# A change to a kernel

A Trainium2 kernel in raw Bass for eight cores. Each change is traced through the code before it is run; then its result is given, and at the end why.

## The kernel

This version passes the check below. Parts that the changes do not touch are left out, as marked.

~~~python
from contextlib import ExitStack
import concourse.bass as bass
from concourse import mybir
P = 128
F32 = mybir.dt.float32
F32R = mybir.dt.float32r
ALU = mybir.AluOpType
ACT = mybir.ActivationFunctionType
CORES = 8
EPS = 1e-5
C, I, F, O = range(4)
COLUMN_OF_GATE = {I: 0, F: 1, O: 2, C: 3}
def at_least(eng, sem, value):
    if value > 0:
        eng.wait_ge(sem, value)
def basis_columns(D):
    half = D // 2
    spans = [(0, half + 2)] * (half // P) + [(0, D)] + [(half, D)] * (half // P - 1)
    starts = [sum(b - a for a, b in spans[:r]) for r in range(len(spans) + 1)]
    return spans, starts
def build(nc, x, w, u, gate_bias, spectrum, spectrum_edge, basis_hi, basis_lo, ffn_bias, blocks_of, out):
    T, B, D = x.shape
    H = u.shape[0]
    KC = D // P
    HALF = D // 2
    assert B == P and D == H == 512 and KC == 4
    SPANS, STARTS = basis_columns(D)
    def gates_of(t):
        return [C, I, O] if t == 0 else [C, I, F, O]
    X_ORDER = [(0, C), (1, C), (0, I), (1, I), (0, O), (1, O), (1, F)]
    X_ORDER += [(t, g) for t in range(2, T) for g in gates_of(t)]
    def x_count(t, g):
        return X_ORDER.index((t, g)) + 1
    def h_count(t, g):
        return 4 * (t - 1) + g + 1
    def last_x_part(t):
        return max(x_count(t, g) for g in gates_of(t))
    def bank_of(t, g):
        return {C: F, I: Y_BANK, O: X2_BANK}[g] if t == 0 else g
    def read_before(t, g):
        if t < 2:
            return (C, 1) if (t, g) == (1, F) else None
        return g, t - 1 if g == F else t
    def seed_count(t, g):
        assert t > 0
        return t
    W_GATES = [C, I, O, F]
    U_GATES = [C, I, F, O]
    WEIGHTS = [("w", g) for g in W_GATES] + [("u", g) for g in U_GATES]
    def pieces(load):
        if load == WEIGHTS[0]:
            return [slice(k, k + 1) for k in range(KC)]
        return [slice(0, 2), slice(2, 4)]
    def split_count(load, piece):
        return sum(len(pieces(l)) for l in WEIGHTS[:WEIGHTS.index(load)]) + piece + 1
    ALL_SPLIT = split_count(WEIGHTS[-1], len(pieces(WEIGHTS[-1])) - 1)
    LATE = 5
    EARLY_Y = 3
    H_BANK, X_BANK, X2_BANK, Y_BANK = 4, 5, 6, 7
    with ExitStack() as ctx:
        def sb(name, shape, dt=F32, where=ctx):
            return where.enter_context(nc.sbuf_tensor(name, shape, dt))
        def sem(name):
            return ctx.enter_context(nc.semaphore(name))
        def raw_and_rounded(name, shape, where=ctx):
            with ExitStack() as loading_raw:
                raw = sb(name + "_raw", shape, F32, loading_raw)
            return raw, sb(name, shape, F32R, where)
        psum = ctx.enter_context(nc.psum_tensor("psum", [P, 8, 512], F32))
        SPREAD_ORDER = (C, I, O, F)
        SPREAD_BANK = {C: F, I: Y_BANK, O: X2_BANK, F: H_BANK}
        M_BANKS = (X_BANK, X2_BANK, Y_BANK, H_BANK)
# ... lines 73 to 75 left out
        def statistics(name):
            return (sb(name + "_bn", [P, T, 6]), sb(name + "_mv", [P, T, 2]), sb(name + "_ve", [P, T, 1]),
                    sb(name + "_rstd", [P, T, 1]))
# ... lines 79 to 82 left out
        y_offset = sb("y_offset", [P, T, 2])
        X_FIRST, X2_RING, Y_RING = 4, 3, 2
        x_tile = sb("x_tile", [P, X_FIRST, D])
        left_hi = [sb(f"left_hi{i}", [P, KC, P], F32R) for i in range(2)]
        left_lo = [sb(f"left_lo{i}", [P, KC, P], F32R) for i in range(2)]
        gate_io = sb("gate_io", [P, H])
        gate_c = sb("gate_c", [P, H])
        gate_f = sb("gate_f", [P, H])
        c_state = sb("c_state", [P, H])
        h_tile = sb("h_tile", [P, H])
        blank_hi = left_lo[1]
        xn = sb("xn", [P, D])
        bias_all = sb("bias_all", [P, 4, H])
        with ExitStack() as loading:
            bias_row = sb("bias_row", [4, H], F32, loading)
            bias_hi = sb("bias_hi", [4, H], F32R, loading)
            bias_lo = sb("bias_lo", [4, H], F32R, loading)
            pick = sb("pick", [4, 4, P], F32R, loading)
        with ExitStack() as folding_rows:
            stage = [sb(f"stage{r}", [P, KC, 512], F32, folding_rows) for r in range(2)]
            real_sum = sb("real_sum", [P, D], F32, folding_rows)
            edge = sb("edge", [P, 2, D], F32, folding_rows)
        with ExitStack() as making_g:
            g_hi = sb("g_hi", [P, KC, D], F32R, making_g)
            g_lo = [sb(f"g_lo{j}", [P, D], F32R, making_g) for j in range(KC)]
            m_sin = sb("m_sin", [P, 2, HALF], F32, making_g)
        xn2 = sb("xn2", [P, D])
        x2 = sb("x2", [P, D])
        x2_hi = [sb(f"x2_hi{i}", [P, KC, P], F32R) for i in range(X2_RING)]
        x2_lo = [sb(f"x2_lo{i}", [P, KC, P], F32R) for i in range(X2_RING)]
        y_tile = sb("y_tile", [P, Y_RING, D])
        ffn_bias_all = sb("ffn_bias_all", [P, D])
        x_late = sb("x_late", [P, D])
        with ExitStack() as transforming:
            t_hi_raw, t_hi = raw_and_rounded("t_hi", [P, STARTS[-1]], transforming)
            t_lo_raw, t_lo = raw_and_rounded("t_lo", [P, STARTS[-1]], transforming)
        x_after = sb("x_after", [P, T - X_FIRST - 1, D])
        sb("fill_after", [P, 2 * (STARTS[-1] + 4) - (T - X_FIRST - 1) * D])
        with ExitStack() as folding:
            f_hi = sb("f_hi", [P, KC, D], F32R, folding)
            f_raw, f_lo = raw_and_rounded("f_lo", [P, KC, D], folding)
        m_hi = sb("m_hi", [P, KC, D], F32R)
        m_raw, m_lo = raw_and_rounded("m_lo", [P, KC, D])
        w_hi, w_lo, w_raw = {}, {}, {}
        with ExitStack() as input_weights:
            w_hi[C] = sb("w_hi_c", [P, KC, H], F32R, input_weights)
            w_raw[C], w_lo[C] = raw_and_rounded("w_lo_c", [P, KC, H], input_weights)
# ... lines 130 to 147 left out
        BLOCK = 32
        NB = P // BLOCK
# ... lines 150 to 153 left out
        def blocks_in(kind, t):
            return {"x": gate_f, "h": gate_io, "x2": xn2}[kind]
        landing = {"x": xn, "h": gate_c, "x2": x2}
        def turns_before(kind, t):
            return len([s for s in range(t) if (kind, s) in turned_by_dma])
# ... lines 159 to 193 left out
        f_hi_ready = sem("f_hi_ready")
        f_lo_ready = sem("f_lo_ready")
        g_done = sem("g_done")
        g_hi_ready = sem("g_hi_ready")
        g_lo_ready = sem("g_lo_ready")
        m_done = sem("m_done")
        m_sin_ready = sem("m_sin_ready")
        m_unfolded = sem("m_unfolded")
        m_hi_ready = sem("m_hi_ready")
        m_lo_ready = sem("m_lo_ready")
        x_stat, h_stat, x1_stat, y_stat = (sem(n + "_stat") for n in ("x", "h", "x1", "y"))
        x_rstd_ready, h_rstd_ready, x1_rstd_ready, y_rstd_ready = (
            sem(n + "_rstd_ready") for n in ("x", "h", "x1", "y"))
# ... lines 207 to 225 left out
        h_turned = sem("h_turned")
        h_hi_ready = sem("h_hi_ready")
        h_lo_ready = sem("h_lo_ready")
        h_shift_ready = sem("h_shift_ready")
        x1_ready = sem("x1_ready")
        xn2_ready = sem("xn2_ready")
        x2_folded = sem("x2_folded")
        x2_turned = sem("x2_turned")
        x2_hi_ready = sem("x2_hi_ready")
        x2_lo_ready = sem("x2_lo_ready")
        y_done = sem("y_done")
        y_seeded = sem("y_seeded")
        y_offset_ready = sem("y_offset_ready")
# ... lines 239 to 248 left out
        HALVES = (slice(0, HALF), slice(HALF, D))
        LATE_BANKS = (Y_BANK, H_BANK, C, I)
        def y_banks(t):
            if t == T - 1:
                return list(zip((F, O), HALVES))
            return [(LATE_BANKS[max(0, t - (T - LATE))], slice(0, D))]
        WARM_PRODUCTS = 6
        G_ORDER = (2, 0, 1, 3)
        def m_count(bank):
            return G_ORDER.index(M_BANKS.index(bank)) + 1
        CHUNK_ORDER = [r for pair in range(KC // 2) for r in (pair, pair + KC // 2)]
        def wait_loaded(eng, load, piece):
            if load == WEIGHTS[0]:
                eng.wait_ge(first_loaded[piece], 16)
            else:
                eng.wait_ge(weight_loaded[load, piece], 16)
        def flat(tile):
            return tile[:].rearrange("p k n -> p (k n)")
        def out_engine(t):
            return "dve" if t == T - 4 else "pool"
        @block.sync
        def _(sp):
            def load_x(t):
                if t > X_FIRST:
                    sp.wait_ge(m_done, KC)
                sp.dma_start(x_at[t], x[t]).then_inc(x_loaded[t], 16)
            def write_blocks(kind, t):
                if (kind, t) in turned_by_dma:
                    sp.wait_ge(blocks_ready[kind], turns_before(kind, t) + 1)
                    sp.dma_start(blocks_of[kind, t], blocks_in(kind, t)[:]).then_inc(blocks_written[kind], 16)
            def read_blocks(kind, t):
                if (kind, t) in turned_by_dma:
                    sp.wait_ge(blocks_written[kind], 16 * (turns_before(kind, t) + 1))
                    source = blocks_of[kind, t].rearrange("(i c) (p e) -> p c i e", i=NB, p=NB)
                    place = landing[kind][:].rearrange("c (i e) -> c i e", i=NB)
                    for p in range(NB):
                        sp.dma_start(place[p * BLOCK:(p + 1) * BLOCK], source[p]).then_inc(landed[kind], 16)
            def load_piece(load, n):
                ks, place = pieces(load)[n], raw_of[load[0]][load[1]]
                source = (w if load[0] == "w" else u).rearrange("(k p) n -> p k n", p=P)
                column = COLUMN_OF_GATE[load[1]] * H
                loaded = first_loaded[n] if load == WEIGHTS[0] else weight_loaded[load, n]
                sp.dma_start(place[:, ks, :], source[:, ks, column:column + H]).then_inc(loaded, 16)
            def load(load):
                for n in range(len(pieces(load))):
                    load_piece(load, n)
            def load_spectrum(r):
                sp.wait_ge(bias_spread, len(SPREAD_ORDER))
                sp.dma_start(stage[r][:], spectrum[r]).then_inc(spectrum_loaded[r], 16)
            def store(t):
                engine = out_engine(t)
                sp.wait_ge(out_ready[engine], len([s for s in range(t + 1) if out_engine(s) == engine]))
                sp.dma_start(out[t], y_at[t]).then_inc(out_stored[t], 16)
# ... lines 302 to 311 left out
            load_spectrum(0)
            sp.dma_start(edge[0:1], spectrum_edge).then_inc(edge_loaded, 16)
            load_spectrum(1)
            sp.dma_start(t_hi_raw[:], basis_hi).then_inc(basis_hi_loaded, 16)
# ... lines 316 to 358 left out
        def _(pe):
            def turn(bank, tile, turned):
                for k in range(KC):
                    mm = pe.transpose(psum[:, bank, k * P:(k + 1) * P], tile[:, k * P:(k + 1) * P], ident[:])
                mm.then_inc(turned, 1)
            def turn_first_x():
                pe.wait_ge(xn_ready, 1)
                for bank, half, turned in zip((X_BANK, X2_BANK), HALVES, (first_half_turned, x_turned)):
                    for k in range(KC // 2):
                        mm = pe.transpose(psum[:, bank, k * P:(k + 1) * P], xn[:, half][:, k * P:(k + 1) * P], ident[:])
                    mm.then_inc(turned, 1)
            def turn_x(t):
                pe.wait_ge(xn_ready, t + 1)
                at_least(pe, x_lo_ready, t)
                turn(X_BANK, xn, x_turned)
            def turn_x2(t):
                pe.wait_ge(x2_folded, 3 * (t + 1))
                at_least(pe, x2_lo_ready, t)
                turn(X2_BANK, x2, x2_turned)
            def piece_with(load, k):
                return next(n for n, ks in enumerate(pieces(load)) if ks.start <= k < ks.stop)
            def wait_split(load, k):
                pe.wait_ge(split_lo, split_count(load, piece_with(load, k)))
            def wait_split_hi(load, k):
                pe.wait_ge(split_hi, split_count(load, piece_with(load, k)))
            def add_to(bank, left, right, last=False):
                return pe.matmul(bank, left, right, start=False, stop=last, skip_group_check=True)
            def x_part(t, g):
                load, bank = ("w", g), psum[:, bank_of(t, g), :]
                first_use = t == (1 if g == F else 0)
                hi, lo = (side[0 if t == 0 else 1] for side in (left_hi, left_lo))
                if t == 0:
                    pe.wait_ge(bias_ready, SPREAD_ORDER.index(g) + 1)
                else:
                    pe.wait_ge(seeded[bank_of(t, g)], seed_count(t, g))
# ... lines 394 to 406 left out
                mm.then_inc(x_done, 1)
            def c_products(t, k, last=False):
                bank = psum[:, bank_of(t, C), :]
                hi, lo = left_hi[t], left_lo[t]
# ... lines 411 to 416 left out
            def first_c_parts():
                pe.wait_ge(bias_ready, SPREAD_ORDER.index(C) + 1)
                pe.wait_ge(first_half_hi_ready, 1)
                pe.wait_ge(x_hi_ready, 1)
# ... lines 421 to 431 left out
                spread_bias(F)
                c_products(0, 3, last=True).then_inc(x_done, 1)
                c_products(1, 3, last=True).then_inc(x_done, 1)
            def h_part(t, g):
                load, bank = ("u", g), psum[:, g, :]
                hi, lo = left_hi[0], left_lo[0]
                pe.wait_ge(h_hi_ready, t)
                for k in range(KC):
                    if t == 1:
                        wait_split_hi(load, k)
                    add_to(bank, hi[:, k, :], u_hi[g][:, k, :])
                pe.wait_ge(h_lo_ready, t)
                for k in range(KC):
                    add_to(bank, lo[:, k, :], u_hi[g][:, k, :])
                for k in range(KC):
                    if t == 1:
                        wait_split(load, k)
                    mm = add_to(bank, hi[:, k, :], u_lo[g][:, k, :], last=k == KC - 1)
                mm.then_inc(gate_done, 1)
            def basis_products(bank, hi, lo, r, start, stop):
                (a, b), s = SPANS[r], STARTS[r]
                right_hi = t_hi[:, s:s + b - a]
                c = HALF if r == OPENING else a
                pe.matmul(bank[:, a:b], hi, right_hi, start=start, stop=False)
                pe.matmul(bank[:, c:b], hi, t_lo[:, s + c - a:s + b - a], start=False, stop=False)
                return pe.matmul(bank[:, a:b], lo, right_hi, start=False, stop=stop)
            OPENING = KC // 2
            def g_chunks(j, chunks):
                columns = slice(j * P, (j + 1) * P)
                for r in chunks:
                    pe.wait_ge(f_lo_ready, CHUNK_ORDER.index(r) + 1)
                    mm = basis_products(psum[:, M_BANKS[j], :], f_hi[:, r, columns], f_lo[:, r, columns], r,
                                        r == OPENING, r == KC - 1)
                return mm
            def m_chunks(d, chunks):
                columns = slice(d * P, (d + 1) * P)
                for r in chunks:
                    pe.wait_ge(g_lo_ready, max(G_ORDER.index(r), G_ORDER.index(d)) + 1)
                    mm = basis_products(psum[:, M_BANKS[d], :], g_hi[:, r, columns], g_lo[r][:, columns], r,
                                        r == OPENING, r == KC - 1)
                return mm
            def feed_forward(t):
                hi, lo = x2_hi_at[t], x2_lo_at[t]
                if t == 0:
                    pe.wait_ge(m_lo_ready, KC)
                pe.wait_ge(x2_hi_ready, t + 1)
                for n, (bank_index, columns) in enumerate(y_banks(t)):
                    pe.wait_ge(y_seeded, t + n + 1)
                    bank = psum[:, bank_index, columns]
                    for k in range(KC):
                        add_to(bank, hi[:, k, :], m_hi[:, k, columns])
                        add_to(bank, hi[:, k, :], m_lo[:, k, columns])
                    pe.wait_ge(x2_lo_ready, t + 1)
                    for k in range(KC):
                        mm = add_to(bank, lo[:, k, :], m_hi[:, k, columns], last=k == KC - 1)
                    mm.then_inc(y_done, 1)
            def blank_products(bank):
                return pe.matmul(psum[:, bank, :], blank_hi[:, 0, :], flat(blank_hi), start=True, stop=True)
            def fill(products, bank):
                for _ in range(products):
                    blank_products(bank)
            def spread_bias(g):
                bank, row = psum[:, SPREAD_BANK[g], :], pick[:, COLUMN_OF_GATE[g], :]
                pe.matmul(bank, row, bias_hi[:], start=True, stop=False)
                pe.matmul(bank, row, bias_lo[:], start=False, stop=True).then_inc(bias_spread, 1)
            def turn_h0():
                pe.wait_ge(h_ready, 1)
                pe.wait_ge(bias_ready, SPREAD_ORDER.index(F) + 1)
                turn(H_BANK, h_tile, h_turned)
            def make_g():
                pe.wait_ge(t_hi_ready, 1)
                pe.wait_ge(t_lo_ready, 1)
                for j in G_ORDER:
                    g_chunks(j, (OPENING, 0))
                for j in G_ORDER:
                    g_chunks(j, (1, KC - 1)).then_inc(g_done, 1)
            def make_m():
                for pair in (G_ORDER[:2], G_ORDER[2:]):
                    for d in pair:
                        m_chunks(d, (OPENING, 0))
                    for d in pair:
                        m_chunks(d, (1, KC - 1)).then_inc(m_done, 1)
# ... lines 514 to 554 left out
        def wait_turned(eng, kind, t):
            if (kind, t) in turned_by_dma:
                eng.wait_ge(landed[kind], NB * 16 * (turns_before(kind, t) + 1))
            else:
                turned = {"x": x_turned, "x2": x2_turned, "h": h_turned}[kind]
                eng.wait_ge(turned, len([s for s in range(t + 1) if (kind, s) not in turned_by_dma]))
        def operand_views(operand, kind, t):
# ... lines 562 to 567 left out
            return flat(operand), psum[:, bank, :]
        def lo_views(lo, hi, kind, t):
            lo_view, turned_view = operand_views(lo, kind, t)
            hi_view, _ = operand_views(hi, kind, t)
            return lo_view, turned_view, hi_view.bitcast(F32)
        @block.scalar
        def _(act):
            def weight_hi(load, piece):
                wait_loaded(act, load, piece)
                ks, (kind, g) = pieces(load)[piece], load
                act.copy(hi_of[kind][g][:, ks, :], raw_of[kind][g][:, ks, :]).then_inc(split_hi, 1)
            def weights_hi(load):
                for piece in range(len(pieces(load))):
                    weight_hi(load, piece)
            def first_x_hi():
                operand, turned = operand_views(left_hi[0], "x", 0)
                act.wait_ge(first_half_turned, 1)
                act.copy(operand[:, 0], turned[:, 0]).then_inc(first_half_hi_ready, 1)
                act.wait_ge(x_turned, 1)
                act.copy(operand[:, 1], turned[:, 1]).then_inc(x_hi_ready, 1)
            def x_hi(t):
                wait_turned(act, "x", t)
                if t >= 2:
                    act.wait_ge(x_done, last_x_part(t - 1))
                act.copy(*operand_views(left_hi[1], "x", t)).then_inc(x_hi_ready, 1)
            def h_hi(t):
                wait_turned(act, "h", t)
                if t == 0:
                    act.wait_ge(x_done, x_count(0, O))
                else:
                    act.wait_ge(gate_done, h_count(t, O))
                act.copy(*operand_views(left_hi[0], "h", t)).then_inc(h_hi_ready, 1)
            def gate(t, g):
                if t == 0:
# ... lines 602 to 616 left out
            def seed(t, g):
                if t < T:
                    if t == 1:
                        act.wait_ge(bias_ready, SPREAD_ORDER.index(g) + 1)
                    if read_before(t, g):
                        act.wait_ge(gate_read[read_before(t, g)[0]], read_before(t, g)[1])
                    else:
                        act.wait_ge(banks_opened, 1)
                    act.copy(psum[:, bank_of(t, g), :], bias_all[:, g, :]).then_inc(seeded[bank_of(t, g)], 1)
            def keep_bias(g):
                act.wait_ge(bias_spread, SPREAD_ORDER.index(g) + 1)
                act.copy(bias_all[:, g, :], psum[:, SPREAD_BANK[g], :]).then_inc(bias_ready, 1)
            def seed_y(t, n=0):
                bank, columns = y_banks(t)[n]
                if t == 0:
                    act.wait_ge(ffn_bias_loaded, 16)
                if t == 0 or bank == H_BANK:
                    act.wait_ge(m_unfolded, 3 * m_count(bank))
                    act.wait_ge(m_sin_ready, m_count(bank))
                elif bank == Y_BANK:
                    act.wait_ge(y_normed, t)
                else:
                    act.wait_ge(gate_read[bank], T - 1 if bank == F else T)
                act.copy(psum[:, bank, columns], ffn_bias_all[:, columns]).then_inc(y_seeded, 1)
            def tanh_c(t):
                act.wait_ge(c_ready, t + 1)
                act.activation(gate_c[:], c_state[:], ACT.Tanh).then_inc(tanh_c_ready, 1)
            def edge_row():
                act.wait_ge(edge_loaded, 16)
                act.wait_ge(rows_differed, 2)
                act.copy(stage[0][0:1, 1:3, :], edge[0:1]).then_inc(edge_placed, 1)
            def f_hi_part(n):
                act.wait_ge(cols_folded, 3 * (n + 1))
                act.copy(f_hi[:, CHUNK_ORDER[n], :], f_raw[:, CHUNK_ORDER[n], :]).then_inc(f_hi_ready, 1)
            def g_hi_part(j):
                act.wait_ge(g_done, G_ORDER.index(j) + 1)
                act.activation(g_hi[:, j, :], psum[:, M_BANKS[j], :], ACT.Copy, scale=1.0 / D
                               ).then_inc(g_hi_ready, 1)
            def m_sin_part(n):
                act.wait_ge(m_done, n + 1)
                at_least(act, m_unfolded, 3 * (n - 1))
                act.copy(m_sin[:, n % 2, :], psum[:, M_BANKS[G_ORDER[n]], HALF:D]).then_inc(m_sin_ready, 1)
            def m_hi_part(n):
                act.wait_ge(m_unfolded, 3 * (n + 1))
                act.copy(m_hi[:, G_ORDER[n], :], m_raw[:, G_ORDER[n], :]).then_inc(m_hi_ready, 1)
            def y_norm(t):
                act.wait_ge(y_offset_ready, 2 * (t + 1))
                if Y_RING <= t < T - LATE:
                    act.wait_ge(out_stored[t - Y_RING], 16)
                act.activation(y_at[t], psum[:, y_banks(t)[0][0], :], ACT.Identity,
                               bias=y_offset[:, t, 0:1], scale=y_offset[:, t, 1:2]).then_inc(y_normed, 1)
            def x1_unshift():
                t = T - 1
                act.wait_ge(xn2_ready, T)
                act.wait_ge(minus_shift_ready, 1)
                act.activation(x_at[t], x_at[t], ACT.Identity, bias=minus_shift[:]).then_inc(x1_unshifted, 1)
            def x2_hi_part(t):
                wait_turned(act, "x2", t)
                if X2_RING <= t < T - LATE_X2:
                    act.wait_ge(y_done, t - X2_RING + 1)
                act.copy(*operand_views(x2_hi_at[t], "x2", t)).then_inc(x2_hi_ready, 1)
            act.dma_start(bias_row[:], gate_bias.rearrange("(g n) -> g n", g=4)).then_inc(bias_loaded, 16)
            act.wait_ge(minus_half_ready, 1)
            act.activation(warm[:], minus_half[:], ACT.Sigmoid).then_inc(warm_ready, 1)
            act.wait_ge(bias_loaded, 16)
            act.copy(bias_hi[:], bias_row[:]).then_inc(bias_hi_ready, 1)
            keep_bias(C)
            first_x_hi()
# ... lines 685 to 710 left out
            for t in range(1, T):
# ... lines 712 to 744 left out
                if t == 1:
                    act.wait_ge(basis_hi_loaded, 16)
                    act.copy(t_hi[:], t_hi_raw[:]).then_inc(t_hi_ready, 1)
                    act.wait_ge(basis_lo_loaded, 16)
                    act.copy(t_lo[:], t_lo_raw[:]).then_inc(t_lo_ready, 1)
                if t < T - 1:
                    h_hi(t)
                if t == 1:
                    edge_row()
                    f_hi_part(0)
                    f_hi_part(1)
                if t == 2:
                    m_sin_part(0)
                    for n in range(KC):
                        if n + 1 < KC:
                            m_sin_part(n + 1)
                        m_hi_part(n)
            for t in range(T - LATE + 1, T - 1):
                seed_y(t)
            for n in range(len(HALVES)):
                seed_y(T - 1, n)
            x2_hi_part(T - 1)
# ... lines 767 to 774 left out
        def _(dve):
            def stats(kind, t, tile, stat):
                bn, mv, ve, _ = kind
                dve.bn_stats(bn[:, t, :], tile).then_inc(stat, 1)
                dve.wait_ge(stat, 3 * t + 1)
                dve.bn_aggr(mv[:, t, :], bn[:, t, :]).then_inc(stat, 1)
                dve.wait_ge(stat, 3 * t + 2)
                dve.tensor_scalar_add(ve[:, t, :], mv[:, t, 1:2], EPS).then_inc(stat, 1)
            def normalize(kind, t, out_tile, in_tile, rstd_ready):
                _, mv, _, rstd = kind
                dve.wait_ge(rstd_ready, t + 1)
                return dve.tensor_scalar(out_tile, in_tile, mv[:, t, 0:1], rstd[:, t, :], ALU.subtract, ALU.mult)
            def x_stats(t):
                dve.wait_ge(x_loaded[t], 16)
                stats(x_st, t, x_at[t], x_stat)
            def turn_blocks(kind, t):
                if (kind, t) in turned_by_dma:
                    if kind == "x":
                        dve.wait_ge(xn_ready, t + 1)
                        dve.wait_ge(c_ready, t - 1)
                    if kind == "h":
                        dve.wait_ge(h_ready, t + 1)
                    if kind == "x2":
                        dve.wait_ge(x2_folded, 3 * (t + 1))
                    dve.transpose(blocks_in(kind, t)[:], tile_of[kind][:].rearrange("b (k p c) -> b p k c", k=KC, p=NB)
                                  ).then_inc(blocks_ready[kind], 1)
            def wait_tile_free(kind, t, turned, lo_ready):
                if t > 0 and (kind, t - 1) in turned_by_dma:
                    if landing[kind] is tile_of[kind]:
                        dve.wait_ge(lo_ready, t)
                    else:
                        dve.wait_ge(blocks_ready[kind], turns_before(kind, t))
                elif t > 0:
                    dve.wait_ge(turned, t)
            def x_norm(t):
                wait_tile_free("x", t, x_turned, x_lo_ready)
                normalize(x_st, t, xn[:], x_at[t], x_rstd_ready).then_inc(xn_ready, 1)
            def x_lo(t):
                side = 0 if t == 0 else 1
                if t == 0:
                    dve.wait_ge(first_half_hi_ready, 1)
                dve.wait_ge(x_hi_ready, t + 1)
                dve.tensor_sub(*lo_views(left_lo[side], left_hi[side], "x", t)).then_inc(x_lo_ready, 1)
            def h_lo(t):
                dve.wait_ge(h_hi_ready, t + 1)
                dve.tensor_sub(*lo_views(left_lo[0], left_hi[0], "h", t)).then_inc(h_lo_ready, 1)
            def weight_lo(load, piece):
                ks, (kind, g) = pieces(load)[piece], load
                dve.wait_ge(split_hi, split_count(load, piece))
                dve.tensor_sub(lo_of[kind][g][:, ks, :], raw_of[kind][g][:, ks, :],
                               hi_of[kind][g].bitcast(F32)[:, ks, :]).then_inc(split_lo, 1)
            def weights_lo(load):
                for piece in range(len(pieces(load))):
                    weight_lo(load, piece)
# ... lines 829 to 843 left out
            def cell_h(t):
                dve.wait_ge(tanh_c_ready, t + 1)
                dve.wait_ge(gate_read[O], t + 1)
                wait_tile_free("h", t, h_turned, h_lo_ready)
                at_least(dve, x1_ready, t)
                dve.tensor_mul(h_tile[:], gate_io[:], gate_c[:]).then_inc(h_ready, 1)
            def h_stats(t):
                dve.wait_ge(h_ready, t + 1)
                stats(h_st, t, h_tile[:], h_stat)
# ... lines 853 to 860 left out
            def x2_part(t):
                x2_norm(t)
                x2_fold(t)
            def x2_norm(t):
                if t == 0:
                    dve.wait_ge(m_done, KC)
                at_least(dve, x2_folded, 3 * t)
                at_least(dve, blocks_written["x2"], 16 * turns_before("x2", t))
                normalize(x1_st, t, xn2[:], x_at[t], x1_rstd_ready).then_inc(xn2_ready, 1)
            def x2_fold(t):
                dve.wait_ge(xn2_ready, t + 1)
                wait_tile_free("x2", t, x2_turned, x2_lo_ready)
                dve.tensor_copy(x2[:, 0:D:HALF], xn2[:, 0:D:HALF]).then_inc(x2_folded, 1)
                dve.tensor_add(x2[:, 1:HALF], xn2[:, 1:HALF], xn2[:, D - 1:HALF:-1]).then_inc(x2_folded, 1)
                dve.tensor_sub(x2[:, HALF + 1:D], xn2[:, 1:HALF], xn2[:, D - 1:HALF:-1]).then_inc(x2_folded, 1)
            def x2_lo_part(t):
                dve.wait_ge(x2_hi_ready, t + 1)
                dve.tensor_sub(*lo_views(x2_lo_at[t], x2_hi_at[t], "x2", t)).then_inc(x2_lo_ready, 1)
            def y_bn(t):
                dve.wait_ge(y_done, t + 1)
                dve.bn_stats(y_st[0][:, t, :], psum[:, y_banks(t)[0][0], :]).then_inc(y_summed, 1)
            def y_aggregate(t):
                dve.wait_ge(y_summed, t + 1)
                dve.bn_aggr(y_st[1][:, t, :], y_st[0][:, t, :]).then_inc(y_aggregated, 1)
            def y_add_eps(t):
                dve.wait_ge(y_aggregated, t + 1)
                dve.tensor_scalar_add(y_st[2][:, t, :], y_st[1][:, t, 1:2], EPS).then_inc(y_stat, 1)
            def y_stats(t):
                y_bn(t)
                y_aggregate(t)
                y_add_eps(t)
# ... lines 892 to 898 left out
            def take_from_residual(t):
                dve.wait_ge(y_normed, t + 1)
                dve.tensor_sub(y_at[t], x_at[t], y_at[t]).then_inc(out_ready["dve"], 1)
            def y_last_bn_part(n):
                bank, half = y_banks(T - 1)[n]
                dve.wait_ge(y_done, T + n)
                dve.bn_stats(y_last_bn[:, n, :], psum[:, bank, half]).then_inc(y_summed, 1)
            def y_last_norm():
                t, (_, mv, _, r) = T - 1, y_st
# ... lines 908 to 920 left out
            def fold_rows(r):
                real, real_back, imag, imag_back = (stage[r][:, n, :] for n in range(KC))
                dve.wait_ge(spectrum_loaded[r], 16)
                if r > 0:
                    dve.wait_ge(cols_folded, 3)
                dve.tensor_add(real_sum[:], real, real_back).then_inc(rows_summed, 1)
                dve.tensor_sub(real_back, real_back, real).then_inc(rows_differed, 1)
                dve.wait_ge(rows_summed, 2 * r + 1)
                dve.wait_ge(rows_differed, 2 * r + 1)
                dve.tensor_add(real, imag, imag_back).then_inc(rows_summed, 1)
                dve.tensor_sub(imag, imag, imag_back).then_inc(rows_differed, 1)
            def fold_columns(n):
                r = n // 2
# ... lines 934 to 936 left out
                else:
                    dve.wait_ge(rows_differed, 2 * (r + 1))
                    if r == 0:
                        dve.wait_ge(edge_placed, 1)
                    even, odd = stage[r][:, 2, :], stage[r][:, 1, :]
                f = f_raw[:, CHUNK_ORDER[n], :]
                dve.tensor_copy(f[:, 0:D:HALF], even[:, 0:D:HALF]).then_inc(cols_folded, 1)
                dve.tensor_add(f[:, 1:HALF], even[:, 1:HALF], even[:, D - 1:HALF:-1]).then_inc(cols_folded, 1)
                dve.tensor_sub(f[:, HALF + 1:D], odd[:, D - 1:HALF:-1], odd[:, 1:HALF]).then_inc(cols_folded, 1)
            def f_lo_part(n):
                r = CHUNK_ORDER[n]
                dve.wait_ge(f_hi_ready, n + 1)
                dve.tensor_sub(f_lo[:, r, :], f_raw[:, r, :], f_hi[:, r, :].bitcast(F32)).then_inc(f_lo_ready, 1)
            def g_lo_part(j):
                dve.wait_ge(g_hi_ready, G_ORDER.index(j) + 1)
                dve.scalar_tensor_tensor(out=g_lo[j][:], in0=psum[:, M_BANKS[j], :], scalar=1.0 / D,
                                         in1=g_hi[:, j, :].bitcast(F32), op0=ALU.mult, op1=ALU.subtract
                                         ).then_inc(g_lo_ready, 1)
            def m_unfold(n):
                bank, m, sine = psum[:, M_BANKS[G_ORDER[n]], :], m_raw[:, G_ORDER[n], :], m_sin[:, n % 2, :]
                dve.wait_ge(m_done, n + 1)
                dve.wait_ge(m_sin_ready, n + 1)
                dve.tensor_copy(m[:, 0:D:HALF], bank[:, 0:D:HALF]).then_inc(m_unfolded, 1)
                dve.tensor_add(m[:, 1:HALF], bank[:, 1:HALF], sine[:, 1:HALF]).then_inc(m_unfolded, 1)
                dve.tensor_sub(m[:, D - 1:HALF:-1], bank[:, 1:HALF], sine[:, 1:HALF]).then_inc(m_unfolded, 1)
            def m_lo_part(n):
                d = G_ORDER[n]
                dve.wait_ge(m_hi_ready, n + 1)
                dve.tensor_sub(m_lo[:, d, :], m_raw[:, d, :], m_hi[:, d, :].bitcast(F32)).then_inc(m_lo_ready, 1)
            dve.memset(blank_hi.bitcast(F32)[:], 0.0).then_inc(blank_ready, 1)
            x_stats(0)
# ... lines 968 to 1087 left out
        def _(pool):
            def rstd(kind, t, stat, ready, steps=3):
                _, _, ve, r = kind
                pool.wait_ge(stat, steps * (t + 1))
                pool.tensor_tensor(r[:, t, :], ve[:, t, :], minus_half[:], ALU.pow).then_inc(ready, 1)
            def rstd_x(t):
                rstd(x_st, t, x_stat, x_rstd_ready)
            def rstd_h(t):
                rstd(h_st, t, h_stat, h_rstd_ready)
                pool.wait_ge(h_rstd_ready, t + 1)
                pool.tensor_tensor(h_shift[:, t, :], h_st[1][:, t, 0:1], h_st[3][:, t, :], ALU.mult
                                   ).then_inc(h_shift_ready, 1)
            def rstd_x1(t):
                rstd(x1_st, t, x1_stat, x1_rstd_ready)
            def rstd_y(t):
                rstd(y_st, t, y_stat, y_rstd_ready, steps=1)
            def y_offsets(t):
                _, mv, _, r = y_st
                pool.wait_ge(y_rstd_ready, t + 1)
                pool.tensor_tensor(y_offset[:, t, 0:1], mv[:, t, 0:1], r[:, t, :], ALU.mult).then_inc(y_mean_scaled, 1)
                pool.tensor_scalar(y_offset[:, t, 1:2], r[:, t, :], -1.0, None, ALU.mult).then_inc(y_offset_ready, 1)
                pool.wait_ge(y_mean_scaled, 1)
                pool.tensor_tensor(y_offset[:, t, 0:1], y_offset[:, t, 0:1], h_shift[:, t, :], ALU.add
                                   ).then_inc(y_offset_ready, 1)
            def take_from_residual(t):
                pool.wait_ge(y_normed, t + 1)
                pool.tensor_tensor(y_at[t], x_at[t], y_at[t], ALU.subtract).then_inc(out_ready["pool"], 1)
# ... lines 1115 to 1142 left out
            rstd_y(T - 2)
            y_offsets(T - 2)
            rstd_y(T - 1)
            take_from_residual(T - 2)
def _fourier_basis(n):
    import numpy as np
    half = n // 2
    index = np.outer(np.arange(n), np.arange(n))
    full = np.zeros((n, n))
    full[:half + 1, :half + 1] = np.cos(2.0 * np.pi * (index[:half + 1, :half + 1] % n) / n)
    full[half + 1:, half + 1:] = np.sin(2.0 * np.pi * (index[1:half, 1:half] % n) / n)
    spans, _ = basis_columns(n)
    table = np.concatenate([full[r * P:(r + 1) * P, a:b] for r, (a, b) in enumerate(spans)], axis=1)
    def twelve_bits(a):
        fraction, exponent = np.frexp(a)
        return np.ldexp(np.round(fraction * 2.0 ** 12) / 2.0 ** 12, exponent).astype(np.float32)
    high = twelve_bits(table)
    return high, twelve_bits(table - high)
def _spectrum_layout(real, imag):
    import numpy as np
    half = real.shape[0] // 2
    def mirrored(a):
        return np.concatenate([np.zeros_like(a[:1]), a[:half:-1]])
    parts = np.stack([real[:half], mirrored(real), imag[:half], mirrored(imag)], axis=1)
    return np.ascontiguousarray(parts.reshape(half // P, P, 4, real.shape[1]))
def kernel(**inputs):
    import numpy as np
    import concourse.bacc as bacc
    from concourse.bass_utils import run_bass_kernel_spmd
    x = np.asarray(inputs["L0_attn_input_seq"])
    real, imag = np.asarray(inputs["L0_ffn_w_freq_real"]), np.asarray(inputs["L0_ffn_w_freq_imag"])
    half = real.shape[0] // 2
    basis_hi, basis_lo = _fourier_basis(real.shape[0])
    shared = {
        "w": inputs["L0_attn_w"],
        "u": inputs["L0_attn_u"],
        "gate_bias": inputs["L0_attn_bias"],
        "spectrum": _spectrum_layout(real, imag),
        "spectrum_edge": np.stack([imag[half], real[half]])[None],
        "basis_hi": basis_hi,
        "basis_lo": basis_lo,
        "ffn_bias": inputs["L0_ffn_bias"],
    }
    shared = {n: np.ascontiguousarray(a) for n, a in shared.items()}
    rows = x.shape[1] // CORES
    in_maps = [{"x": np.ascontiguousarray(x[:, c * rows:(c + 1) * rows, :]), **shared} for c in range(CORES)]
    nc = bacc.Bacc("TRN2", target_bir_lowering=False, num_devices=CORES, dynamic_dma_scratch_size=4096)
    args = [nc.dram_tensor(n, a.shape, mybir.dt.from_np(a.dtype), kind="ExternalInput").ap()
            for n, a in in_maps[0].items()]
    args.append({(kind, t): nc.dram_tensor(f"blocks_{kind}{t}", [P, x.shape[2]], F32, kind="Internal").ap()
                 for kind in ("x", "h", "x2") for t in range(x.shape[0])})
    args.append(nc.dram_tensor("out", in_maps[0]["x"].shape, F32, kind="ExternalOutput").ap())
    build(nc, *args)
    results = run_bass_kernel_spmd(nc, in_maps, core_ids=list(range(CORES))).results
    return np.concatenate([r["out"] for r in results], axis=1)
~~~

## The check

Each version is built for the chip and then run in the instruction-level simulator with its race detector on. The run must end, and the outputs must be finite and agree with the reference within bounds. A version can fail by a data race, a semaphore race, a deadlock, NaN or inf, wrong values, a read of memory that it has not written, or a refusal by the build. The simulator fills memory that was never written with NaN and refuses most reads of bytes that still belong to an earlier tile. The race detector takes semaphore waits and drains, with what follows from them, as order. Queue order serves between TensorE's matmuls and transposes, except in the row-tile case below; on another engine it does not order a compute instruction's write after an earlier compute instruction's read, whatever the distance. It also counts as data races, when nothing orders them, two engines on one PSUM bank and 32-partition quadrant, reads included; two matmuls from different row tiles of one tiling mode into one bank and quadrant; and two Pool instructions in which different Q7 cores both read or both write the same 16 partitions, the cores being counted from each operand's start partition. A wait on an engine's compute instruction covers its earlier compute instructions. Most reads of SBUF or PSUM bytes last written under another tensor's name are refused, padding included.

## Change 1, to the kernel above

~~~diff
--- before.py
+++ after.py
@@ -14,8 +14,8 @@
     if value > 0:
         eng.wait_ge(sem, value)
 def basis_columns(D):
-    half = D // 2
-    spans = [(0, half + 2)] * (half // P) + [(0, D)] + [(half, D)] * (half // P - 1)
+    assert D == 4 * P
+    spans = [(P, 2 * P + 2), (0, P), (P, 3 * P), (3 * P, D)]
     starts = [sum(b - a for a, b in spans[:r]) for r in range(len(spans) + 1)]
     return spans, starts
 def build(nc, x, w, u, gate_bias, spectrum, spectrum_edge, basis_hi, basis_lo, ffn_bias, blocks_of, out):
@@ -105,9 +105,10 @@
         with ExitStack() as making_g:
             g_hi = sb("g_hi", [P, KC, D], F32R, making_g)
             g_lo = [sb(f"g_lo{j}", [P, D], F32R, making_g) for j in range(KC)]
-            m_sin = sb("m_sin", [P, 2, HALF], F32, making_g)
+            m_second = sb("m_second", [P, 2, HALF], F32, making_g)
         xn2 = sb("xn2", [P, D])
         x2 = sb("x2", [P, D])
+        halves = sb("halves", [P, 2, HALF + 2])
         x2_hi = [sb(f"x2_hi{i}", [P, KC, P], F32R) for i in range(X2_RING)]
         x2_lo = [sb(f"x2_lo{i}", [P, KC, P], F32R) for i in range(X2_RING)]
         y_tile = sb("y_tile", [P, Y_RING, D])
@@ -117,7 +118,6 @@
             t_hi_raw, t_hi = raw_and_rounded("t_hi", [P, STARTS[-1]], transforming)
             t_lo_raw, t_lo = raw_and_rounded("t_lo", [P, STARTS[-1]], transforming)
         x_after = sb("x_after", [P, T - X_FIRST - 1, D])
-        sb("fill_after", [P, 2 * (STARTS[-1] + 4) - (T - X_FIRST - 1) * D])
         with ExitStack() as folding:
             f_hi = sb("f_hi", [P, KC, D], F32R, folding)
             f_raw, f_lo = raw_and_rounded("f_lo", [P, KC, D], folding)
@@ -197,7 +197,8 @@
         g_hi_ready = sem("g_hi_ready")
         g_lo_ready = sem("g_lo_ready")
         m_done = sem("m_done")
-        m_sin_ready = sem("m_sin_ready")
+        m_second_ready = sem("m_second_ready")
+        m_halved = sem("m_halved")
         m_unfolded = sem("m_unfolded")
         m_hi_ready = sem("m_hi_ready")
         m_lo_ready = sem("m_lo_ready")
@@ -229,6 +230,7 @@
         h_shift_ready = sem("h_shift_ready")
         x1_ready = sem("x1_ready")
         xn2_ready = sem("xn2_ready")
+        x2_halved = sem("x2_halved")
         x2_folded = sem("x2_folded")
         x2_turned = sem("x2_turned")
         x2_hi_ready = sem("x2_hi_ready")
@@ -262,6 +264,9 @@
                 eng.wait_ge(first_loaded[piece], 16)
             else:
                 eng.wait_ge(weight_loaded[load, piece], 16)
+        def by_quarter(row):
+            quarters = row.rearrange("p (a b n) -> p a b n", a=2, b=2)
+            return quarters[:, :, 1, :], quarters[:, :, 0, :]
         def flat(tile):
             return tile[:].rearrange("p k n -> p (k n)")
         def out_engine(t):
@@ -372,7 +377,7 @@
                 at_least(pe, x_lo_ready, t)
                 turn(X_BANK, xn, x_turned)
             def turn_x2(t):
-                pe.wait_ge(x2_folded, 3 * (t + 1))
+                pe.wait_ge(x2_folded, 2 * (t + 1))
                 at_least(pe, x2_lo_ready, t)
                 turn(X2_BANK, x2, x2_turned)
             def piece_with(load, k):
@@ -452,23 +457,24 @@
                 (a, b), s = SPANS[r], STARTS[r]
                 right_hi = t_hi[:, s:s + b - a]
                 c = HALF if r == OPENING else a
-                pe.matmul(bank[:, a:b], hi, right_hi, start=start, stop=False)
-                pe.matmul(bank[:, c:b], hi, t_lo[:, s + c - a:s + b - a], start=False, stop=False)
-                return pe.matmul(bank[:, a:b], lo, right_hi, start=False, stop=stop)
+                pe.matmul(bank[:, a:b], hi, right_hi, start=start, stop=False, skip_group_check=True)
+                pe.matmul(bank[:, c:b], hi, t_lo[:, s + c - a:s + b - a], start=False, stop=False,
+                          skip_group_check=True)
+                return pe.matmul(bank[:, a:b], lo, right_hi, start=False, stop=stop, skip_group_check=True)
             OPENING = KC // 2
             def g_chunks(j, chunks):
                 columns = slice(j * P, (j + 1) * P)
                 for r in chunks:
                     pe.wait_ge(f_lo_ready, CHUNK_ORDER.index(r) + 1)
                     mm = basis_products(psum[:, M_BANKS[j], :], f_hi[:, r, columns], f_lo[:, r, columns], r,
-                                        r == OPENING, r == KC - 1)
+                                        r != 0, r != OPENING)
                 return mm
             def m_chunks(d, chunks):
                 columns = slice(d * P, (d + 1) * P)
                 for r in chunks:
                     pe.wait_ge(g_lo_ready, max(G_ORDER.index(r), G_ORDER.index(d)) + 1)
                     mm = basis_products(psum[:, M_BANKS[d], :], g_hi[:, r, columns], g_lo[r][:, columns], r,
-                                        r == OPENING, r == KC - 1)
+                                        r != 0, r != OPENING)
                 return mm
             def feed_forward(t):
                 hi, lo = x2_hi_at[t], x2_lo_at[t]
@@ -632,7 +638,7 @@
                     act.wait_ge(ffn_bias_loaded, 16)
                 if t == 0 or bank == H_BANK:
                     act.wait_ge(m_unfolded, 3 * m_count(bank))
-                    act.wait_ge(m_sin_ready, m_count(bank))
+                    act.wait_ge(m_second_ready, m_count(bank))
                 elif bank == Y_BANK:
                     act.wait_ge(y_normed, t)
                 else:
@@ -652,10 +658,11 @@
                 act.wait_ge(g_done, G_ORDER.index(j) + 1)
                 act.activation(g_hi[:, j, :], psum[:, M_BANKS[j], :], ACT.Copy, scale=1.0 / D
                                ).then_inc(g_hi_ready, 1)
-            def m_sin_part(n):
+            def m_second_part(n):
                 act.wait_ge(m_done, n + 1)
-                at_least(act, m_unfolded, 3 * (n - 1))
-                act.copy(m_sin[:, n % 2, :], psum[:, M_BANKS[G_ORDER[n]], HALF:D]).then_inc(m_sin_ready, 1)
+                at_least(act, m_halved, 3 * (n - 1))
+                _, second = by_quarter(psum[:, M_BANKS[G_ORDER[n]], :])
+                act.copy(m_second[:, n % 2, :].rearrange("p (a n) -> p a n", a=2), second).then_inc(m_second_ready, 1)
             def m_hi_part(n):
                 act.wait_ge(m_unfolded, 3 * (n + 1))
                 act.copy(m_hi[:, G_ORDER[n], :], m_raw[:, G_ORDER[n], :]).then_inc(m_hi_ready, 1)
@@ -754,10 +761,10 @@
                     f_hi_part(0)
                     f_hi_part(1)
                 if t == 2:
-                    m_sin_part(0)
+                    m_second_part(0)
                     for n in range(KC):
                         if n + 1 < KC:
-                            m_sin_part(n + 1)
+                            m_second_part(n + 1)
                         m_hi_part(n)
             for t in range(T - LATE + 1, T - 1):
                 seed_y(t)
@@ -795,7 +802,7 @@
                     if kind == "h":
                         dve.wait_ge(h_ready, t + 1)
                     if kind == "x2":
-                        dve.wait_ge(x2_folded, 3 * (t + 1))
+                        dve.wait_ge(x2_folded, 2 * (t + 1))
                     dve.transpose(blocks_in(kind, t)[:], tile_of[kind][:].rearrange("b (k p c) -> b p k c", k=KC, p=NB)
                                   ).then_inc(blocks_ready[kind], 1)
             def wait_tile_free(kind, t, turned, lo_ready):
@@ -864,15 +871,24 @@
             def x2_norm(t):
                 if t == 0:
                     dve.wait_ge(m_done, KC)
-                at_least(dve, x2_folded, 3 * t)
+                at_least(dve, x2_folded, 2 * t)
                 at_least(dve, blocks_written["x2"], 16 * turns_before("x2", t))
                 normalize(x1_st, t, xn2[:], x_at[t], x1_rstd_ready).then_inc(xn2_ready, 1)
             def x2_fold(t):
                 dve.wait_ge(xn2_ready, t + 1)
+                if t == 0:
+                    dve.wait_ge(m_unfolded, 3 * KC)
+                dve.tensor_copy(halves[:, :, 0:HALF + 1:HALF], xn2[:, 0:D:P].rearrange("p (i h) -> p h i", h=2)
+                                ).then_inc(x2_halved, 1)
+                dve.tensor_add(halves[:, 0, 1:HALF], xn2[:, 1:HALF], xn2[:, D - 1:HALF:-1]).then_inc(x2_halved, 1)
+                dve.tensor_sub(halves[:, 1, 1:HALF], xn2[:, 1:HALF], xn2[:, D - 1:HALF:-1]).then_inc(x2_halved, 1)
+                dve.wait_ge(x2_halved, 4 * t + 1)
+                dve.tensor_scalar_mul(halves[:, 1, HALF:HALF + 1], xn2[:, 3 * P:3 * P + 1], -1.0).then_inc(x2_halved, 1)
+                dve.wait_ge(x2_halved, 4 * (t + 1))
                 wait_tile_free("x2", t, x2_turned, x2_lo_ready)
-                dve.tensor_copy(x2[:, 0:D:HALF], xn2[:, 0:D:HALF]).then_inc(x2_folded, 1)
-                dve.tensor_add(x2[:, 1:HALF], xn2[:, 1:HALF], xn2[:, D - 1:HALF:-1]).then_inc(x2_folded, 1)
-                dve.tensor_sub(x2[:, HALF + 1:D], xn2[:, 1:HALF], xn2[:, D - 1:HALF:-1]).then_inc(x2_folded, 1)
+                sums, differences = by_quarter(x2[:])
+                dve.tensor_add(sums, halves[:, :, 0:P], halves[:, :, HALF:P:-1]).then_inc(x2_folded, 1)
+                dve.tensor_sub(differences, halves[:, :, 0:P], halves[:, :, HALF:P:-1]).then_inc(x2_folded, 1)
             def x2_lo_part(t):
                 dve.wait_ge(x2_hi_ready, t + 1)
                 dve.tensor_sub(*lo_views(x2_lo_at[t], x2_hi_at[t], "x2", t)).then_inc(x2_lo_ready, 1)
@@ -953,12 +969,18 @@
                                          in1=g_hi[:, j, :].bitcast(F32), op0=ALU.mult, op1=ALU.subtract
                                          ).then_inc(g_lo_ready, 1)
             def m_unfold(n):
-                bank, m, sine = psum[:, M_BANKS[G_ORDER[n]], :], m_raw[:, G_ORDER[n], :], m_sin[:, n % 2, :]
+                bank, m = psum[:, M_BANKS[G_ORDER[n]], :], m_raw[:, G_ORDER[n], :]
+                first, second = by_quarter(bank)[0], m_second[:, n % 2, :].rearrange("p (a n) -> p a n", a=2)
                 dve.wait_ge(m_done, n + 1)
-                dve.wait_ge(m_sin_ready, n + 1)
-                dve.tensor_copy(m[:, 0:D:HALF], bank[:, 0:D:HALF]).then_inc(m_unfolded, 1)
-                dve.tensor_add(m[:, 1:HALF], bank[:, 1:HALF], sine[:, 1:HALF]).then_inc(m_unfolded, 1)
-                dve.tensor_sub(m[:, D - 1:HALF:-1], bank[:, 1:HALF], sine[:, 1:HALF]).then_inc(m_unfolded, 1)
+                at_least(dve, m_unfolded, 3 * n)
+                dve.tensor_copy(halves[:, :, P], bank[:, HALF:D:P]).then_inc(m_halved, 1)
+                dve.wait_ge(m_second_ready, n + 1)
+                dve.tensor_add(halves[:, :, 0:P], first, second).then_inc(m_halved, 1)
+                dve.tensor_sub(halves[:, :, HALF:P:-1], first, second).then_inc(m_halved, 1)
+                dve.wait_ge(m_halved, 3 * (n + 1))
+                dve.tensor_copy(m[:, 0:D:HALF], halves[:, 0, 0:HALF + 1:HALF]).then_inc(m_unfolded, 1)
+                dve.tensor_add(m[:, 1:HALF], halves[:, 0, 1:HALF], halves[:, 1, 1:HALF]).then_inc(m_unfolded, 1)
+                dve.tensor_sub(m[:, D - 1:HALF:-1], halves[:, 0, 1:HALF], halves[:, 1, 1:HALF]).then_inc(m_unfolded, 1)
             def m_lo_part(n):
                 d = G_ORDER[n]
                 dve.wait_ge(m_hi_ready, n + 1)
@@ -1146,11 +1168,24 @@
             take_from_residual(T - 2)
 def _fourier_basis(n):
     import numpy as np
-    half = n // 2
-    index = np.outer(np.arange(n), np.arange(n))
+    quarter = n // 4
+    even, odd = 2 * np.arange(quarter), 2 * np.arange(quarter) + 1
+    slot = np.arange(quarter)
+    turn = 2.0 * np.pi / n
+    def cos(rows, columns):
+        return np.cos(turn * (np.outer(rows, columns) % n))
+    def sin(rows, columns):
+        return np.sin(turn * (np.outer(rows, columns) % n))
     full = np.zeros((n, n))
-    full[:half + 1, :half + 1] = np.cos(2.0 * np.pi * (index[:half + 1, :half + 1] % n) / n)
-    full[half + 1:, half + 1:] = np.sin(2.0 * np.pi * (index[1:half, 1:half] % n) / n)
+    second_cos, first_cos, first_sin, second_sin = (slice(q * quarter, (q + 1) * quarter) for q in range(4))
+    full[0:quarter, first_cos] = cos(even, slot)
+    full[0:quarter, 2 * quarter] = cos(even, [quarter])[:, 0]
+    full[quarter:2 * quarter, second_cos] = cos(odd, slot)
+    full[2 * quarter, first_cos] = cos([n // 2], slot)[0]
+    full[2 * quarter, 2 * quarter] = 1.0
+    full[2 * quarter + 1:3 * quarter, 2 * quarter + 1:3 * quarter] = sin(even[1:], slot[1:])
+    full[3 * quarter:, 3 * quarter] = sin(odd, [quarter])[:, 0]
+    full[3 * quarter:, 3 * quarter + 1:] = sin(odd, slot[1:])
     spans, _ = basis_columns(n)
     table = np.concatenate([full[r * P:(r + 1) * P, a:b] for r, (a, b) in enumerate(spans)], axis=1)
     def twelve_bits(a):
@@ -1158,27 +1193,34 @@
         return np.ldexp(np.round(fraction * 2.0 ** 12) / 2.0 ** 12, exponent).astype(np.float32)
     high = twelve_bits(table)
     return high, twelve_bits(table - high)
+def _evens_first(n):
+    import numpy as np
+    low = np.concatenate([np.arange(0, n // 2, 2), np.arange(1, n // 2, 2)])
+    return np.concatenate([low, [n // 2], n - low[:0:-1]])
 def _spectrum_layout(real, imag):
     import numpy as np
+    order = _evens_first(real.shape[0])
     half = real.shape[0] // 2
+    real, imag = real[order][:, order], imag[order][:, order]
     def mirrored(a):
         return np.concatenate([np.zeros_like(a[:1]), a[:half:-1]])
     parts = np.stack([real[:half], mirrored(real), imag[:half], mirrored(imag)], axis=1)
-    return np.ascontiguousarray(parts.reshape(half // P, P, 4, real.shape[1]))
+    edge = np.stack([imag[half], real[half]])[None]
+    return np.ascontiguousarray(parts.reshape(half // P, P, 4, real.shape[1])), edge
 def kernel(**inputs):
     import numpy as np
     import concourse.bacc as bacc
     from concourse.bass_utils import run_bass_kernel_spmd
     x = np.asarray(inputs["L0_attn_input_seq"])
     real, imag = np.asarray(inputs["L0_ffn_w_freq_real"]), np.asarray(inputs["L0_ffn_w_freq_imag"])
-    half = real.shape[0] // 2
+    spectrum, edge = _spectrum_layout(real, imag)
     basis_hi, basis_lo = _fourier_basis(real.shape[0])
     shared = {
         "w": inputs["L0_attn_w"],
         "u": inputs["L0_attn_u"],
         "gate_bias": inputs["L0_attn_bias"],
-        "spectrum": _spectrum_layout(real, imag),
-        "spectrum_edge": np.stack([imag[half], real[half]])[None],
+        "spectrum": spectrum,
+        "spectrum_edge": edge,
         "basis_hi": basis_hi,
         "basis_lo": basis_lo,
         "ffn_bias": inputs["L0_ffn_bias"],
~~~

### Trace

1. Hunks in order.
- `basis_columns`: spans become (128,258), (0,128), (128,384), (384,512).
- `m_sin` is renamed `m_second`; a new `halves` [P,2,258] F32 is allocated after `x2`.
- `fill_after` is removed.
- Semaphores: `m_second_ready`, `m_halved` and `x2_halved` are new.
- `by_quarter` is new: it gives two [P,2,128] views of a 512-column row.
- `turn_x2`, `turn_blocks`, `x2_norm`: `x2_folded` counts go from 3 to 2 per step.
- `basis_products`: `skip_group_check`; start flag `r != 0`, stop flag `r != OPENING`.
- `seed_y`, `m_second_part`: wait names and the ACT read of the M bank change.
- `x2_fold`, `m_unfold`: rewritten through `halves`.
- Host side: a quarter basis and an evens-first order for the spectrum.

2. Do the basis shapes agree? The widths are 130+128+256+128 = 642, so the starts are 0, 130, 258, 514, 642. The host builds `table` from the same spans, giving [128,642], and `t_hi_raw` is [P, STARTS[-1]]. For r=2 the low product starts at c=HALF, leaving out columns 128:256. There the only nonzero row is row 256, `cos([n // 2], slot)`, which is plus or minus 1 and has no low part. These agree.

3. Do the new start flags destroy a partial sum? Chunks go 2, 0, then 1, 3. Chunk 2 starts and writes 128:384. Chunk 0 has start False and adds on 128:258, inside those written columns. Chunk 1 starts on 0:128, and the Trainium skill (PSUM) says that `first_mm` clears the bits of the whole bank but leaves the data. No later product writes 128:384, so the sums there stand. Chunk 3 starts on 384:512 and likewise only needs its own bits. All 512 columns are covered, and the banks of the other `j` are separate. Nothing is lost.

4. Is the unfolding algebra right? Columns 0:128 hold the odd cosines O, 128:256 the even cosines E, 256 holds E(128), 257:384 the even sines, 384 the odd sine at 128, and 385:512 the odd sines. `by_quarter` gives first = (E, odd sine) and second = (O, even sine). E+O goes to slots 0..127 and E−O to 256..129. The odd sine is symmetric about 128 and the even sine antisymmetric, so the same signs hold. Slot 128 comes from `bank[:, HALF:D:P]`, columns 256 and 384. The mixed slots `halves[:,1,0]` and `halves[:,1,256]` are not read, since the unfold uses 1:HALF of that half.

5. Does `x2_fold` feed the matching rows? The copy puts x[0], x[256] in half 0 and x[128], x[384] in half 1 at slots 0 and 256; then slot 256 of half 1 becomes −x[384]. The sum at column 384 is x[128]−x[384], and the difference at column 256 is x[128]+x[384]. Both are what those rows need. The host order maps position 512−p to n−low[p], so the mirrored fold still holds.

6. Counts in `x2_fold`: each t adds 4 to `x2_halved`. At t=0 the negation waits for 1 (the copy), and the folds wait for 4; at t=1 these are 5 and 8. `x2_folded` adds 2. The next `x2_norm` waits for 2t before xn2 and then `halves` are rewritten. The write after read on `halves` is closed there.

7. Counts in `m_unfold`: `m_halved` adds 3 per n, and `dve.wait_ge(m_halved, 3 * (n + 1))` precedes the reads of `halves`. `at_least(dve, m_unfolded, 3 * n)` precedes its rewriting. ACT reuses the two `m_second` slots after `m_halved` reaches 3(n−1); for n=2 that is 3, when the readers of n=0 have ended. This ring holds.

8. Who touches the M bank at the same time? DVE now does:
`dve.wait_ge(m_done, n + 1)`
`dve.tensor_copy(halves[:, :, P], bank[:, HALF:D:P]).then_inc(m_halved, 1)`
`dve.wait_ge(m_second_ready, n + 1)`
ACT does `act.wait_ge(m_done, n + 1)`, then `at_least(act, m_halved, 3 * (n - 1))`, then copies `second` out of `psum[:, M_BANKS[G_ORDER[n]], :]`. For n=0 the bank is M_BANKS[2] = Y_BANK on both engines, over all 128 partitions. The old code put the wait for `m_sin_ready` ahead of the first DVE read; the new copy stands ahead of the corresponding wait.

9. Can anything else order the pair at n=0? For ACT first, DVE would need a wait on something ACT does at or after `m_second_part(0)`. The next ACT work is `m_second_part(1)`, whose count 2 no printed DVE line awaits before `m_unfold(1)`, and `m_hi_part(0)`, which itself waits for `m_unfolded` 3, after the DVE copy. For DVE first, ACT would need a wait on the copy or later DVE work. The copy raises only `m_halved`, and ACT's threshold at n=0 is −3, so no wait is issued. Later DVE work stands behind `m_second_ready` 1, which ACT has not yet given. An earlier ACT wait on it would therefore be a cycle. DVE's main loop is left out, but any order in it that avoids deadlock meets this argument. The two reads are unordered. The Trainium skill (PSUM) states that a ScalarE read and a VectorE read in one bank and quadrant collide, and the check counts reads too.

10. A second place: `halves` lies behind `xn2` and `x2`, where `making_g` was. If addresses are reused stack-wise, as `x2_norm`'s wait for `m_done` KC suggests, `halves` begins 4096 bytes in, over `g_hi[:, 2]`. `m_unfold(0)` writes it at `m_done` 1, while PE still reads g_hi chunk 2 for d=1 and d=3. A left-out earlier `x2_norm(0)` on DVE would cover this, but none is printed, so it remains a possible further race of the same class.

11. Removal of `fill_after`: the transform tables take 2×642 = 1284 floats, and `x_after` takes (T−5)·512. For T of 8 or more, `x_after` is the larger, so f_hi starts beyond t_lo. T itself is not printed, and this point cannot be closed.

12. Weighing: the algebra, the flags and the counters hold. The DVE copy of columns 256 and 384 against ACT's read of the same PSUM bank has no order on any schedule. It is met at n=0, before any output could be compared. The possible overlap of `halves` with g_hi would also be a data race. The forecast is a data race, a PSUM bank conflict between ACT and DVE.

Verdict before the run: it fails with a data race (chance of passing: 4 in 100).

### Result

The version failed with a data race.

~~~text
RaceCondition: Single-core race (core 0)
WRITE(halves) without proper synchronization with prior op READ(g_hi) which is PE instruction #378, but this WRITE is only synchronized with PE instructions through #371.
Prior Instruction I-798 :  PE Matmult wait:S[g_lo_ready]>=3 out=[dt.float32@psum_set+3200:[[4096, 128], [1, 256]]] in=[dt.float32r@t_hi_set+258:[[642, 128], [1, 256]], dt.float32r@g_hi_set+1152:[[2048, 128], [1, 128]]] start_tensor_calc=True stop_tensor_calc=False tile_size=(128, 128) tile_position=(0, 0) 
Current Instruction I-2121 : DVE TensorCopy wait:S[m_done]>=1 out=[dt.float32@halves_set+128:[[516, 128], [258, 2]]] in=[dt.float32@psum_set+3840:[[4096, 128], [128, 2]]]  update:S[m_halved]++1
~~~

## Trying a fix

Step 10 found it: `halves_set+128` lies on `g_hi_set+1152`, read by PE #378 (d=1), while DVE waits only `m_done` 1. `halves` needs unshared bytes, hence after `x_late`. Step 8's bank conflict needs `m_second_ready` awaited before the copy.

~~~diff
--- before.py
+++ after.py
@@ -109,5 +109,4 @@
         xn2 = sb("xn2", [P, D])
         x2 = sb("x2", [P, D])
-        halves = sb("halves", [P, 2, HALF + 2])
         x2_hi = [sb(f"x2_hi{i}", [P, KC, P], F32R) for i in range(X2_RING)]
         x2_lo = [sb(f"x2_lo{i}", [P, KC, P], F32R) for i in range(X2_RING)]
@@ -115,4 +114,5 @@
         ffn_bias_all = sb("ffn_bias_all", [P, D])
         x_late = sb("x_late", [P, D])
+        halves = sb("halves", [P, 2, HALF + 2])
         with ExitStack() as transforming:
             t_hi_raw, t_hi = raw_and_rounded("t_hi", [P, STARTS[-1]], transforming)
@@ -974,6 +974,6 @@
                 dve.wait_ge(m_done, n + 1)
                 at_least(dve, m_unfolded, 3 * n)
+                dve.wait_ge(m_second_ready, n + 1)
                 dve.tensor_copy(halves[:, :, P], bank[:, HALF:D:P]).then_inc(m_halved, 1)
-                dve.wait_ge(m_second_ready, n + 1)
                 dve.tensor_add(halves[:, :, 0:P], first, second).then_inc(m_halved, 1)
                 dve.tensor_sub(halves[:, :, HALF:P:-1], first, second).then_inc(m_halved, 1)
~~~

After `x_late`, `halves` starts 6144 floats past the base of `making_g`, beyond both that scope (4608) and `folding_rows` (5632). The tiles between return to their old addresses, and the space total stays. ACT's read of each M bank now ends before DVE's first, and `m_second_part(n)` waits on nothing in `m_unfold(n)`, only for `m_halved` 3(n−1) from earlier ones, so the moved wait closes no cycle. Left-out waits, the unprinted T behind the removed `fill_after`, and the numerical bounds remain the risks; none looks likely. Chance of passing: 82 in 100.

The patched version passed the check.

The run confirms that the patched version passes the check; it was not run on a chip. Moving `halves` cures the overlap and keeps the whole change. "`halves` needs unshared bytes" is too strong: a DVE wait for `m_done` `KC` before the first write would also order it. The hoisted wait orders ACT's read of each M bank before DVE's first. No run tested that hunk alone, so the run does not show that the check needed it.

## Why change 1 failed

The check wants a write ordered after an earlier read by another engine, and stack reuse hides which read that is. Before the change, no tensor that took those bytes later was written that early. The new `halves` was, at `m_done` 1, while the products of d=1 and d=3 had still to read chunk 2 of `g_hi`. A chip could be harmed: PE might load overwritten weights. The Trainium skill's big-picture page calls unsynchronised access to one memory a real hazard.

The trace in hindsight. The forecast of a data race was right, but the cause it ranked first was not the one reported. Step 12's "a PSUM bank conflict between ACT and DVE" was not the first failure. That was step 10, which the trace left as "a possible further race"; its layout was a guess, and the message settles it, as it settles that no left-out earlier `x2_norm(0)` covers the write.

The bank pair of steps 8 and 9 was not run to a report; the patched version orders it, with the wait ahead of the copy. Step 11 could not be closed from the code, since T is not printed; the patched version also lacks `fill_after`, so its removal is not a fault that the check finds.

To carry over. When a change adds a tensor after a closed allocation stack, find whose bytes it lands on, and check that its first write there is ordered after the last use of those bytes, by a wait of its own or by what follows from earlier waits. A wait for the first product alone does not cover the later ones.
